# Reordering of the shared and routed FFN units, and a per-batch schedule for the closing sum, layernorm and output

A Trainium2 kernel in raw Bass, reviewed for correctness before it was run.

## The reference

~~~python
import numpy as np
import jax
import jax.numpy as jnp
def _softmax(x, axis=-1):
    return jax.nn.softmax(x, axis=axis)
def _gelu(x):
    return jax.nn.gelu(x, approximate=True)
def _silu(x):
    return jax.nn.silu(x)
def _sigmoid(x):
    return jax.nn.sigmoid(x)
def _layernorm(x, axis=-1, eps=1e-05):
    m = jnp.mean(x, axis=axis, keepdims=True)
    v = jnp.var(x, axis=axis, keepdims=True)
    return (x - m) / jnp.sqrt(v + eps)
def _scatter_add(tgt, idx, src, axis=0):
    return tgt.at[idx].add(src)
def _segment_sum(src, seg, n):
    return jax.ops.segment_sum(src, seg, n)
kernel_name = 'mk_seq_postln_d1_jaxref_r8_0a2040'
def setup_inputs(seed: int=0):
    np.random.seed(seed)
    _w = jnp.asarray
    def _L0_attn_setup():
        import jax, jax.numpy as jnp
        import numpy as np
        N_HEAD = 16
        PAGE_SIZE = 32
        ROPE_THETA = 10000.0
        def _rope_tables(T, D, dtype):
            inv = 1.0 / ROPE_THETA ** (np.arange(0, D, 2, dtype=np.float32) / D)
            ang = np.outer(np.arange(T, dtype=np.float32), inv)
            return (jnp.asarray(np.cos(ang), dtype), jnp.asarray(np.sin(ang), dtype))
        def _apply_rope(x, cos, sin):
            x1 = x[..., 0::2]
            x2 = x[..., 1::2]
            c = cos[None, :, None, :]
            s = sin[None, :, None, :]
            out = jnp.stack([x1 * c - x2 * s, x1 * s + x2 * c], axis=-1)
            return out.reshape(x.shape)
        key = jax.random.key(seed)
        ks = jax.random.split(key, 6)
        B, T, E = (2, 256, 128)
        L = E // 2
        sc = lambda fan: 1.0 / np.sqrt(fan)
        return {'x': jax.random.normal(ks[0], (B, T, E), jnp.float32), 'wq': jax.random.normal(ks[1], (E, E), jnp.float32) * sc(E), 'w_down': jax.random.normal(ks[2], (E, L), jnp.float32) * sc(E), 'wk_up': jax.random.normal(ks[3], (L, E), jnp.float32) * sc(L), 'wv_up': jax.random.normal(ks[4], (L, E), jnp.float32) * sc(L), 'wo': jax.random.normal(ks[5], (E, E), jnp.float32) * sc(E)}
    _L0_attn_in = _L0_attn_setup()
    def _L0_ffn_setup():
        import jax, jax.numpy as jnp
        import numpy as np
        D, H, O, E, TOPK = (128, 512, 128, 8, 2)
        B, S = (4, 128)
        key = jax.random.key(seed)
        ks = jax.random.split(key, 12)
        std = 0.02
        return {'hidden_states': jax.random.normal(ks[0], (B, S, D), dtype=jnp.float32), 'norm_weight': jnp.ones((D,), dtype=jnp.float32), 'router_w': jax.random.normal(ks[1], (E, D), dtype=jnp.float32) * std, 'sw1': jax.random.normal(ks[2], (D, H), dtype=jnp.float32) * (1.0 / np.sqrt(D)), 'sb1': jnp.zeros((H,), dtype=jnp.float32), 'sw2': jax.random.normal(ks[3], (H, O), dtype=jnp.float32) * (1.0 / np.sqrt(H)), 'sb2': jnp.zeros((O,), dtype=jnp.float32), 'ew1': jax.random.normal(ks[4], (E, D, H), dtype=jnp.float32) * (1.0 / np.sqrt(D)), 'eb1': jnp.zeros((E, H), dtype=jnp.float32), 'ew2': jax.random.normal(ks[5], (E, H, O), dtype=jnp.float32) * (1.0 / np.sqrt(H)), 'eb2': jnp.zeros((E, O), dtype=jnp.float32)}
    _L0_ffn_in = _L0_ffn_setup()
    _d = {'L0_attn_x': _L0_attn_in['x'], 'L0_attn_wq': _L0_attn_in['wq'], 'L0_attn_w_down': _L0_attn_in['w_down'], 'L0_attn_wk_up': _L0_attn_in['wk_up'], 'L0_attn_wv_up': _L0_attn_in['wv_up'], 'L0_attn_wo': _L0_attn_in['wo'], 'L0_ffn_norm_weight': _L0_ffn_in['norm_weight'], 'L0_ffn_router_w': _L0_ffn_in['router_w'], 'L0_ffn_sw1': _L0_ffn_in['sw1'], 'L0_ffn_sb1': _L0_ffn_in['sb1'], 'L0_ffn_sw2': _L0_ffn_in['sw2'], 'L0_ffn_sb2': _L0_ffn_in['sb2'], 'L0_ffn_ew1': _L0_ffn_in['ew1'], 'L0_ffn_eb1': _L0_ffn_in['eb1'], 'L0_ffn_ew2': _L0_ffn_in['ew2'], 'L0_ffn_eb2': _L0_ffn_in['eb2']}
    _x0 = _d['L0_attn_x']
    _d['L0_attn_x'] = jax.random.normal(jax.random.fold_in(jax.random.key(seed), 1), (8, 512, 128), dtype=_x0.dtype)
    del _x0
    return _d
def reference(L0_attn_x, L0_attn_wq, L0_attn_w_down, L0_attn_wk_up, L0_attn_wv_up, L0_attn_wo, L0_ffn_norm_weight, L0_ffn_router_w, L0_ffn_sw1, L0_ffn_sb1, L0_ffn_sw2, L0_ffn_sb2, L0_ffn_ew1, L0_ffn_eb1, L0_ffn_ew2, L0_ffn_eb2):
    def _L0_attn_ref(x, wq, w_down, wk_up, wv_up, wo):
        import jax, jax.numpy as jnp
        import numpy as np
        N_HEAD = 16
        PAGE_SIZE = 32
        ROPE_THETA = 10000.0
        def _rope_tables(T, D, dtype):
            inv = 1.0 / ROPE_THETA ** (np.arange(0, D, 2, dtype=np.float32) / D)
            ang = np.outer(np.arange(T, dtype=np.float32), inv)
            return (jnp.asarray(np.cos(ang), dtype), jnp.asarray(np.sin(ang), dtype))
        def _apply_rope(x, cos, sin):
            x1 = x[..., 0::2]
            x2 = x[..., 1::2]
            c = cos[None, :, None, :]
            s = sin[None, :, None, :]
            out = jnp.stack([x1 * c - x2 * s, x1 * s + x2 * c], axis=-1)
            return out.reshape(x.shape)
        B, T, E = x.shape
        H = N_HEAD
        D = E // H
        q = (x @ wq).reshape(B, T, H, D)
        lat = x @ w_down
        k = (lat @ wk_up).reshape(B, T, H, D)
        v = (lat @ wv_up).reshape(B, T, H, D)
        cos, sin = _rope_tables(T, D, x.dtype)
        q = _apply_rope(q, cos, sin)
        k = _apply_rope(k, cos, sin)
        scale = 1.0 / jnp.sqrt(jnp.asarray(D, x.dtype))
        scores = jnp.einsum('bqhd,bkhd->bhqk', q, k) * scale
        pages = jnp.arange(T) // PAGE_SIZE
        allowed = pages[None, :] <= pages[:, None]
        scores = jnp.where(allowed[None, None], scores, jnp.finfo(scores.dtype).min)
        attn = jax.nn.softmax(scores, axis=-1)
        out = jnp.einsum('bhqk,bkhd->bqhd', attn, v).reshape(B, T, E)
        return out @ wo
    def _L0_ffn_ref(hidden_states, norm_weight, router_w, sw1, sb1, sw2, sb2, ew1, eb1, ew2, eb2):
        import jax, jax.numpy as jnp
        import numpy as np
        D, H, O, E, TOPK = (128, 512, 128, 8, 2)
        B, S = (4, 128)
        b, s, d = hidden_states.shape
        var = jnp.mean(jnp.square(hidden_states), axis=-1, keepdims=True)
        normed = hidden_states * jax.lax.rsqrt(var + 1e-08) * norm_weight
        shared = jnp.maximum(normed @ sw1 + sb1, 0.0) @ sw2 + sb2
        flat = normed.reshape(-1, d)
        T = flat.shape[0]
        probs = jax.nn.sigmoid(flat @ router_w.T)
        scores, idx = jax.lax.top_k(probs, TOPK)
        w = scores / (jnp.sum(scores, axis=-1, keepdims=True) + 1e-06)
        comb = jnp.zeros((T, E), dtype=flat.dtype)
        comb = comb.at[jnp.arange(T)[:, None], idx].add(w)
        h = jnp.maximum(jnp.einsum('td,edh->teh', flat, ew1) + eb1[None, :, :], 0.0)
        eo = jnp.einsum('teh,eho->teo', h, ew2) + eb2[None, :, :]
        routed = jnp.einsum('teo,te->to', eo, comb)
        return shared + routed.reshape(b, s, -1)
    x = L0_attn_x
    x = _layernorm(x + _L0_attn_ref(x, L0_attn_wq, L0_attn_w_down, L0_attn_wk_up, L0_attn_wv_up, L0_attn_wo), axis=-1)
    x = _layernorm(x + _L0_ffn_ref(x, L0_ffn_norm_weight, L0_ffn_router_w, L0_ffn_sw1, L0_ffn_sb1, L0_ffn_sw2, L0_ffn_sb2, L0_ffn_ew1, L0_ffn_eb1, L0_ffn_ew2, L0_ffn_eb2), axis=-1)
    return x
_drawn_inputs = setup_inputs
def setup_inputs(seed=0):
    import zlib
    import numpy as np
    out = dict(_drawn_inputs(seed))
    spreads = {'L0_ffn_norm_weight': (1.0, 0.2),
     'L0_ffn_sb1': (0.0, 0.1),
     'L0_ffn_sb2': (0.0, 0.1),
     'L0_ffn_eb1': (0.0, 0.1),
     'L0_ffn_eb2': (0.0, 0.1)}
    factors = {}
    for name, (base, spread) in spreads.items():
        noise = np.random.default_rng([zlib.crc32(name.encode()), seed]).standard_normal(out[name].shape)
        drawn = base * np.exp(spread * noise) if base else spread * noise
        out[name] = jnp.asarray(drawn.astype(out[name].dtype))
    for name, factor in factors.items():
        out[name] = (out[name] * factor).astype(out[name].dtype)
    return out
~~~

## The kernel before

This version passed the check below.

Parts that the change does not touch are left out, as marked.

~~~python
from contextlib import ExitStack
import numpy as np
import concourse.bass as bass
from concourse import mybir
F32 = mybir.dt.float32
BF16 = mybir.dt.bfloat16
F32R = mybir.dt.float32r
U32 = mybir.dt.uint32
ACT = mybir.ActivationFunctionType
ALU = mybir.AluOpType
AXIS_X = mybir.AxisListType.X
P = 128
N_HEAD = 16
PAGE = 32
ROPE_THETA = 10000.0
TOPK = 2
LN_EPS = 1e-5
RMS_EPS = 1e-8
TOPK_EPS = 1e-6
HALF = 64
PARTS = 3
RUNS = [(0, 0, 3), (0, 1, 2), (0, 2, 1)]
MASK_BIG = -1.0e38
class Engine:
    def __init__(self, engine):
        self.engine, self.past = engine, {}
    def wait_ge(self, sem, value):
        if value > self.past.get(sem.name, 0):
            self.past[sem.name] = value
            self.engine.wait_ge(sem, value)
def due(starts, step, offset=0):
    return [b for b, first in starts.items() if first + offset == step]
def build(nc, x, xT_in, wq2, w_downT, wkv_up, wo, norm_weight, router_wT, sw1, sw2, sb2, b1T_in,
          ew1, ew2, eb2, rope_cos, rope_sin, stack_rows, ident_in, ident_bf_in,
          before_in, prior_in, region_in, thresholds_in, upto_in, tile_index_in, token_in, place_in, out):
    B, T, E = x.shape
    L = w_downT.shape[0]
    D = E // N_HEAD
    NE, _, H = ew1.shape
    assert E == P and D == 8 and T == 512
    QT = T // P
    NT = B * QT
    HT = H // P
    NP = N_HEAD // 2
    GH = 4
    NG = N_HEAD // GH
    PPB = P // PAGE
    N_MASK = QT * (PPB - 1)
    ROWS_CONST = PARTS + N_MASK
    ROW_TERM = PARTS
    ROW_MASK = ROW_TERM + D * sum(n for _, _, n in RUNS)
    PIECES = 2 * len(RUNS)
    DEPTH = ROW_MASK + N_MASK
    assert DEPTH <= HALF
    SCALE = 1.0 / float(np.sqrt(D))
    VW = 32
    PAIR = 2 * D
    SLOTS = 10
    LAG = 34
    NSTACK = 3
    FT = 2 * P
    ROWS = NT * P + FT
    N_TILES = NT * P * TOPK // FT + NE - 1
    MAX_E_TILES = NT * P // FT
    N_FULL = -(-((B - 2) * T * TOPK - NE * (FT - 1)) // FT)
    NBUF = 4
    NPROB = 14
    N_SHARED = NT // 2
    ROW_W = E + 4
    GROUPS = B * NG
    PER_B = NG * SLOTS
    PER_H = PER_B // 2
    END = GROUPS * SLOTS + LAG
    PROJECT = {(b, s): PER_B * b + (-52, -39)[s] for b in range(B) for s in range(2)}
    PROJECT[1, 1] = PROJECT[1, 0] + 6
    LOADS = {(b, s): PROJECT[b, s] + 13 for b in range(B) for s in range(2)}
    MAXIMA = {(b, half): PER_B * b + PER_H * (half + 1) for b in range(B) for half in range(2)}
    VALUES = {b: PER_B * b + 14 for b in range(B)}
    BASE = {b: LAG + PER_B * (b + 1) for b in range(B)}
    NAMES = ("heads0", "heads1", "attnT", "wo", "stats0", "stats1", "aggr", "norm", "xn", "token", "xnT", "low",
             "router", "gate", "above", "equal", "earlier", "either", "order", "chosen", "share", "total", "rank",
             "scaled", "row", "rows", "scatter")
    OFFSETS = dict.fromkeys(range(B - 3), (10, 11, 15, 19, 20, 21, 22, 26, 34, 39, 41, 44, 46, 49, 50, 51, 52, 53, 54,
                                           55, 56, 57, 58, 58, 59, 60, 62))
    OFFSETS[B - 3] = (10, 11, 15, 19, 20, 21, 22, 26, 34, 34, 37, 39, 40, 42, 43, 44, 45, 46, 47,
                      48, 49, 50, 50, 51, 52, 53, 54)
    OFFSETS[B - 2] = (7, 8, 11, 13, 14, 14, 15, 16, 21, 21, 24, 25, 26, 28, 29, 29, 30, 30, 31,
                      31, 32, 32, 33, 33, 34, 35, 40)
    OFFSETS[B - 1] = (1, 2, 3, 4, 4, 4, 4, 5, 6, 7, 8, 8, 9, 10, 10, 10, 10, 11, 11,
                      11, 11, 12, 12, 12, 13, 13, 14)
    LATE = (B - 2, B - 1)
    FINISH = {(name, b): BASE[b] + at for b in range(B) for name, at in zip(NAMES, OFFSETS[b], strict=True)}
    SCATTER = {(b, n): FINISH["scatter", b] + (2 * n if b < B - 3 else n)
               for b in range(B) for n in range(TOPK * QT)}
    SPLIT = {e: END + e // 2 for e in range(NE)}
    SPLIT_SHARED = END - PER_B
    CUM_FULL = FINISH["row", B - 3]
    PLAN_FULL, PLAN = END, FINISH["rows", B - 1] + 1
    units = [("shared", m) for m in range(4)]
    for u in range(N_FULL):
        units += [("routed", u)] + ([("shared", 4 + u // 3)] if u % 3 == 2 else [])
    N_EARLY = len(units)
    first_late = len([unit for unit in units if unit[0] == "shared"])
    units += [("routed", u) for u in range(N_FULL, N_TILES)]
    units += [("shared", m) for m in range(first_late, N_SHARED)]
    place_of = {unit: n for n, unit in enumerate(units)}
    N_UNITS = len(units)
    assert N_UNITS == N_SHARED + N_TILES
    SUMS = END + place_of["routed", N_TILES - 1] + 6
    BIAS = {b: END + N_EARLY + 2 + 2 * b for b in range(B)}
    FIRST, LAST = PROJECT[0, 0], SUMS + B + 4
    def unit_at(n):
        return units[n] if 0 <= n < N_UNITS else (None, None)
    def finishing(name, step):
        return [b for b in range(B) if FINISH[name, b] == step]
    def scores_at(step):
        return (*divmod(step - LAG, SLOTS), *divmod(step, SLOTS))
    ring_a, ring_d, tail = {}, {}, {}
    for step in range(FIRST, LAST):
        X, sx, M, s = scores_at(step)
        to_act = [("exp", X * SLOTS + sx)] if 0 <= X < GROUPS else []
        to_dve = [("max", M * SLOTS + s)] if 0 <= M < GROUPS else []
        to_act += [("maxima", b, half) for b, half in due(MAXIMA, step, 6)]
        to_act += [("values", b) for b in due(VALUES, step)]
        to_act += [("fold", 0)] if step == FIRST else []
        for b, s in due(PROJECT, step):
            to_dve += [("plain", b, s), ("swapped", b, s)]
        for c in range(2):
# ... lines 129 to 136 left out
        for key in to_dve:
            ring_d[key] = len(ring_d)
        if step >= END:
            for key in to_act + to_dve:
                tail[key] = len(tail)
    RING_A = len([key for key in ring_a if key not in tail])
    RING_D = len([key for key in ring_d if key not in tail])
    tail_keys = list(tail)
    pooled = {("setup", n): n for n in range(5)}
    for step in range(FIRST, LAST):
        for at, job in ((3, "rope"), (7, "rest1"), (8, "mid"), (9, "low")):
            for b, s in due(PROJECT, step, at):
# ... lines 149 to 160 left out
    with ctx:
        def sb(name, shape, dt=F32, side="left"):
            return ctx.enter_context(nc.sbuf_tensor(name, shape, dt, side=side))
        def sem(name):
            return ctx.enter_context(nc.semaphore(name))
        psum = ctx.enter_context(nc.psum_tensor("psum", [P, 8, 512], F32))
        A_BANKS, D_BANKS, PV_BANK, TURN_BANK, TAIL_BANK = (0, 1, 2, 3), (4, 5, 6), 7, 6, 7
# ... lines 168 to 191 left out
        W = H + HT * E
        Q_WORDS = K_WORDS = NP * T // 2
        S_WORDS = Q_WORDS + K_WORDS
        recycled = sb("recycled", [P, max(2 * S_WORDS, (NE + 1) * W)])
        w_sb = recycled[:, 0:(NE + 1) * W].rearrange("p (f w) -> p f w", w=W)
        FIRST_FFNS = S_WORDS // W
# ... lines 198 to 220 left out
        def asb(name, shape, dt=F32):
            return att.enter_context(nc.sbuf_tensor(name, shape, dt))
# ... lines 223 to 231 left out
        V_BLOCK = GH * VW + PAIR
# ... lines 233 to 273 left out
        scr_qk = nc.dram_tensor("scr_qk", [B, 2, PARTS * P, T], BF16, kind="Internal").ap()
        xs_dram = nc.dram_tensor("xs_dram", [NE * ROWS + FT, ROW_W], F32, kind="Internal").ap()
        ys_dram = nc.dram_tensor("ys_dram", [TOPK * NT * P + NBUF * FT, E], F32, kind="Internal").ap()
        scr_m = nc.dram_tensor("scr_m", [B, 2, PARTS * N_HEAD // 2, T], BF16, kind="Internal").ap()
# ... lines 278 to 309 left out
        N_LATE = 16 * 12
        N_ROWS = 16 * 6
# ... lines 312 to 319 left out
        def full(*key):
            return (s_a_full, ring_a[key] + 1) if key in ring_a else (s_d_full, ring_d[key] + 1)
        def done(*key):
            return (s_a_done, ring_a[key] + 1) if key in ring_a else (s_d_done, ring_d[key] + 1)
        def bank_free(*key):
            if key in tail:
                k = tail[key]
                return done(*tail_keys[k - 1]) if k else (s_outT, 2 * B)
            if key in ring_a:
                return s_a_done, ring_a[key] - len(A_BANKS) + 1
            return s_d_done, ring_d[key] - len(D_BANKS) + 1
        def xn_did(b):
            return (s_xn, 6 * (b - LATE[0]) + 5) if b in LATE else pool_did("xn", b)
        def xn_lo_did(b):
            return (s_xn, 6 * (b - LATE[0]) + 6) if b in LATE else pool_did("xn_lo", b)
        def load_of(b):
            return 16 * 2 * (PIECES + 1) * (b // NSTACK + 1)
# ... lines 337 to 339 left out
            return (G * SLOTS + s) % NPROB
        def pv_of_slot(G, s):
            return 4 * G + 1 + (0 if s < GH else 2 if s < 2 * GH else 3)
        def exp_plan(g, s):
            if s < GH:
                return [(g * GH + (s ^ 1), 0, 0)]
            if s < 2 * GH:
                return [(g * GH + (s - GH ^ 1), 1, 0), (g * GH + (s - GH ^ 1), 3, 3 * P)]
            return [(g * GH + (2 * GH + 1 - s) + 2 * i, 2, 2 * P * i) for i in range(2)]
        def max_plan(g, s):
            if s < GH:
                return [(g * GH + s, 3, 0)]
            if s < 2 * GH:
                return [(g * GH + s - GH, 2, 0), (g * GH + s - GH, 0, 3 * P)]
            return [(g * GH + (s - 2 * GH) + 2 * i, 1, 2 * P * i) for i in range(2)]
        pair_of = lambda m: slice(2 * m, 2 * m + 2)
        rows_of = lambda dram, first: dram[bass.ds(first, FT), :].rearrange("(p j) e -> p j e", p=P)
        def memory_of_attention(engine):
            engine.wait_ge(s_pv, 4 * GROUPS)
            engine.wait_ge(s_mneg, 5 * 2 * B)
            engine.wait_ge(*done("maxima", B - 1, 1))
            engine.wait_ge(*pool_did("low", B - 1, 1))
            for half in range(2):
                engine.wait_ge(s_mst[half], 16 * B)
            for s_ in range(2):
                engine.wait_ge(s_store[s_], 16 * B)
        def slot(s, c):
            return PARTS - 1 - c if s else c
        def stack_piece(b, s, n):
            n, hp = divmod(n, 2)
            first = RUNS[n][s]
# ... lines 371 to 374 left out
        def sync_program():
# ... lines 376 to 378 left out
            def place_rows(i):
                bf = lambda s, first, n: (stack_rows[s, first:first + n, :].bitcast(BF16).unsqueeze(1)
                                          .broadcast_to([n, NP, T]))
                for hp in range(2):
# ... lines 383 to 400 left out
            def load_tile(u):
                full_only = u < N_FULL
                sp.wait_ge(s_table, 1 if full_only else 2)
                row = nc.sync.value_load(table[0:1, 1, u:u + 1], min_val=0, max_val=NE * ROWS)
                if not full_only:
                    sp.wait_ge(s_pad, 16 * (NE + 1))
                for i in range(2):
                    sp.wait_ge(s_scatter[i], 16 * TOPK * QT * (B // 2 - (1 if full_only else 0)))
                if u >= NBUF:
                    sp.wait_ge(s_turn, u - NBUF + 1)
# ... lines 411 to 428 left out
            for step in range(FIRST, LAST):
                for b, half in due(MAXIMA, step, 7):
                    sp.wait_ge(*done("maxima", b, half))
                    dma(scr_m[b, half], mT[half][:, :]).then_inc(s_mst[half], 16)
                    sp.wait_ge(s_mst[half], 16 * (b + 1))
                    sp.wait_ge(*done("max", PER_B * b + PER_H * (half + 1) - 1))
                    for hp in range(2):
                        dma(q_stack[b % NSTACK][HALF * hp:HALF * hp + PARTS, 4 * half:4 * half + 4, :],
# ... lines 437 to 490 left out
            for r in range(NBUF):
                sp.wait_ge(s_ys[r], 16 * 2 * len(range(r, N_TILES, NBUF)))
            sp.wait_ge(s_w2, N_TILES)
            sp.wait_ge(s_wlo, NE)
            for b in range(B):
                for k in range(TOPK):
                    first = k * NT * P + b * T
                    dma(y_pair[:, b, k, :, :],
                        ys_dram[first:first + T, :].rearrange("(q p) e -> p q e", p=P)).then_inc(s_yin[b], 16)
            out_v = out.rearrange("b (q p) e -> b p q e", p=P)
            for b in range(B):
                sp.wait_ge(s_final, QT * (b + 1))
                dma(out_v[b], x_tok[:, b * QT:(b + 1) * QT, :]).then_inc(s_out, 16)
            sp.wait_ge(s_out, 16 * B)
        def tensor_program():
# ... lines 506 to 566 left out
            def project_out(n, w2):
                bank = psum[:, 4 + n % 2, :]
                pe.wait_ge(s_g, 2 * n + 2)
                pe.wait_ge(s_y, n - 1)
                for j in range(2):
                    for t4 in range(HT):
# ... lines 573 to 701 left out
        def scalar_program():
# ... lines 703 to 713 left out
            for step in range(FIRST, LAST):
# ... lines 715 to 779 left out
                for b in finishing("token", step):
                    act.wait_ge(s_late, N_LATE)
                    act.wait_ge(s_scatter[b % 2], 16 * TOPK * QT * (b // 2))
                    activate(xn[b % 2][:, :, E + 1], token[:, b * QT:(b + 1) * QT], ACT.Copy).then_inc(s_token, 1)
                if step == SPLIT_SHARED:
                    act.wait_ge(s_w_shared, 32)
                    act.wait_ge(s_late, N_LATE)
                    activate(w1_shared[:, 0, :], w_sb[:, 0, 0:H], ACT.Copy, scale=nw_col[:, 0:1]).then_inc(s_whi0, 1)
                for e in due(SPLIT, step):
                    act.wait_ge(s_weights, 16 * 2 * NE)
                    memory_of_attention(act)
                    activate(w1_split[:, e, 0, :], w_sb[:, e + 1, 0:H], ACT.Copy, scale=nw_col[:, 0:1]
                             ).then_inc(s_whi, 1)
                n = step - END
                kind, u = unit_at(n + 1)
                if kind == "routed":
                    memory_of_attention(act)
                    act.wait_ge(s_turn, u + 1)
                    if u >= 2:
                        act.wait_ge(s_hid, 2 * (place_of["routed", u - 2] + 1))
                    activate(x_hi[u % 2][:, :], psum[:, TURN_BANK, 0:FT], ACT.Copy
                             ).then_inc(s_xhi, 1)
                kind, u = unit_at(n)
                if kind == "shared":
                    act.wait_ge(*pool_did("low", B - 1, 1))
                    relu(n, lambda t4: b1T[:, t4:t4 + 1])
                if kind == "routed":
                    act.wait_ge(s_table, 1 if u < N_FULL else 2)
                    expert = nc.scalar.value_load(table[0:1, 0, u:u + 1], min_val=0, max_val=NE - 1)
                    relu(n, lambda t4: b1T[:, bass.ds((expert + 1) * HT + t4, 1)])
                b = step - SUMS - 2
                if 0 <= b < B:
                    act.wait_ge(s_frstd, 2 * b + 2)
                    for t in range(b * QT, (b + 1) * QT):
                        activate(x_tok[:, t, :], x_tok[:, t, :], ACT.Identity, bias=f_shift[:, t:t + 1],
                                 scale=f_rstd[:, t:t + 1]).then_inc(s_final, 1)
        def vector_program():
            v = nc.vector
            def plan_full_tiles():
                memory_of_attention(dve)
                n = N_FULL
                index = tile_index[:, 0:n, :]
                per_tile = lambda a: a[:, :].unsqueeze(1).broadcast_to([P, n, NE])
                dve.wait_ge(s_plan, 1)
                v.tensor_tensor(over[:, :, :], cum_full[:, :].unsqueeze(2).broadcast_to([P, NE, MAX_E_TILES]),
                                thresholds[:, :, :], ALU.is_gt).then_inc(s_plan, 1)
                dve.wait_ge(s_plan, 2)
# ... lines 827 to 833 left out
                v.tensor_tensor(passed[:, 0:n, :], index, per_tile(cum), ALU.is_ge).then_inc(s_plan, 1)
                v.tensor_scalar(left[:, :], cum[:, :], float(n), None, ALU.min).then_inc(s_plan, 1)
                dve.wait_ge(s_plan, 6)
                v.tensor_tensor(passed_n[:, 0:n, :], passed[:, 0:n, :], per_tile(n_tiles), ALU.mult).then_inc(s_plan, 1)
# ... lines 838 to 853 left out
            def plan_other_tiles():
# ... lines 855 to 880 left out
                v.tensor_reduce(t_before[:, others], passed_n[:, 0:n, :], AXIS_X, ALU.add).then_inc(s_plan, 1)
                v.tensor_reduce(t_expert[:, others], passed[:, 0:n, :], AXIS_X, ALU.add).then_inc(s_plan, 1)
                dve.wait_ge(s_plan, 26)
                v.scalar_tensor_tensor(out=t_before[:, others], in0=tile_index[:, 0:n, 0], scalar=gone[:, 0:1],
                                       in1=t_before[:, others], op0=ALU.add, op1=ALU.subtract).then_inc(s_plan, 1)
                v.tensor_scalar(t_row[:, others], t_expert[:, others], float(ROWS), None, ALU.mult).then_inc(s_plan, 1)
                v.tensor_scalar(table[:, 0, others], t_expert[:, others], float(NE - 1), None, ALU.min
                                ).then_inc(s_plan, 1)
                dve.wait_ge(s_plan, 29)
                v.scalar_tensor_tensor(out=t_row[:, others], in0=t_before[:, others], scalar=float(FT),
                                       in1=t_row[:, others], op0=ALU.mult, op1=ALU.add).then_inc(s_plan, 1)
                dve.wait_ge(s_plan, 30)
                v.tensor_scalar(table[:, 1, others], t_row[:, others], float(NE * ROWS), None, ALU.min
                                ).then_inc(s_table, 1)
            expert = {}
            tiles_of = lambda b: slice(b * QT, (b + 1) * QT)
            v.memset(pad[:, :, 0:E], 0.0)
            v.memset(pad[:, :, E:E + 1], -1.0)
            v.memset(pad[:, :, E + 2:], 0.0)
            v.memset(pad[:, :, E + 1:E + 2], float(1 << 20)).then_inc(s_padtile, 1)
            v.memset(ones[:, :], 1.0)
            v.memset(chosen[:, 0:QT - 1, :], 0.0)
            for step in range(FIRST, LAST):
                if step == LAG + PER_B + 30:
                    dve.wait_ge(s_late, N_LATE)
                    v.tensor_scalar(rwT[:, :], rwT_raw[:, :], nw_col[:, 0:1], None, ALU.mult)
                    v.tensor_copy(filled[:, :], region[:, :]).then_inc(s_setup, 1)
                    for r in range(NBUF):
                        ins = v.tensor_scalar(spill[:, r, :], place[:, :], float(TOPK * NT * P + FT * r), None,
                                              ALU.add)
                    ins.then_inc(s_spill, 1)
                X, sx, M, s = scores_at(step)
                if 0 <= M < GROUPS:
                    b, g = divmod(M, NG)
                    key = ("max", M * SLOTS + s)
                    bank = bank_of(*key)
                    h = max_plan(g, s)[0][0]
                    dve.wait_ge(*full(*key))
                    if s < GH:
                        ins = v.tensor_reduce(mx[b % 2][:, h, 6:7], bank, AXIS_X, ALU.max)
                    elif s < 2 * GH:
                        ins = v.tensor_reduce(mx[b % 2][:, h, 0:4], bank.rearrange("p (a k) -> p a k", k=P),
                                              AXIS_X, ALU.max)
                    else:
                        ins = v.tensor_reduce(mx[b % 2][:, h:h + 3:2, 4], bank.rearrange("p (h k) -> p h k", h=2),
                                              AXIS_X, ALU.max)
                    ins.then_inc(s_d_done, 1)
                for b, half in due(MAXIMA, step):
                    at = 5 * (2 * b + half)
                    heads = mx[b % 2][:, half * N_HEAD // 2:(half + 1) * N_HEAD // 2, :]
                    m = heads[:, :, 3:7].rearrange("p h q -> p q h")
                    part = lambda c: m_parts[:, :, c * N_HEAD // 2:(c + 1) * N_HEAD // 2]
                    dve.wait_ge(*done("max", PER_B * b + PER_H * (half + 1) - 1))
                    v.tensor_reduce(heads[:, :, 5], heads[:, :, 0:3], AXIS_X, ALU.max).then_inc(s_mneg, 1)
                    dve.wait_ge(s_mneg, at + 1)
                    if b or half:
# ... lines 937 to 968 left out
                for c in range(2):
                    for b in finishing(f"heads{c}", step):
# ... lines 971 to 973 left out
                        if c or b:
                            dve.wait_ge(*(done("heads", b, 0) if c else done("heads", b - 1, 1)))
                        v.reciprocal(rsum[:, :], heads[:, :, D]).then_inc(s_norm, 1)
                        dve.wait_ge(s_norm, 2 * b + c + 1)
# ... lines 978 to 988 left out
                for k in range(2):
                    for b in finishing(f"stats{k}", step):
                        dve.wait_ge(*done("wo", b))
                        if b:
                            dve.wait_ge(*pool_did("norm", b - 1, 5 if b - 1 in LATE else 7))
                            if b - 1 in LATE:
                                dve.wait_ge(s_xn, 6 * (b - 1 - LATE[0]) + 4)
                        for j in (2 * k, 2 * k + 1):
                            v.bn_stats(stats[:, j, :], x_tok[:, b * QT + j, :]).then_inc(s_mom, 1)
                for b in finishing("aggr", step):
                    dve.wait_ge(s_mom, 2 * QT * b + QT)
                    for j in range(QT):
                        v.bn_aggr(moments[:, j, :], stats[:, j, :]).then_inc(s_mom, 1)
                for b in finishing("xn", step):
                    if b in LATE:
# ... lines 1004 to 1010 left out
                        dve.wait_ge(*pool_did("norm", b, 5))
                        dve.wait_ge(s_scatter[b % 2], 16 * TOPK * QT * (b // 2))
                        v.tensor_tensor(xn[b % 2][:, :, 0:E], x_tok[:, b * QT:(b + 1) * QT, :],
                                        rms[:, :].unsqueeze(2).broadcast_to([P, QT, E]), ALU.mult).then_inc(s_xn, 1)
# ... lines 1015 to 1086 left out
                for b in finishing("row", step):
# ... lines 1088 to 1092 left out
                    dve.wait_ge(s_route, 18 * b + 17)
                    v.tensor_reduce(row_f[:, :, :], picked[:, TOPK:, :, :], AXIS_X, ALU.add).then_inc(s_route, 1)
                for b in finishing("rows", step):
                    tiles = slice(b * QT, (b + 1) * QT)
# ... lines 1097 to 1119 left out
                if kind == "routed":
                    dve.wait_ge(s_table, 1 if u < N_FULL else 2)
                    dve.wait_ge(s_wlo, NE)
                    expert[u] = v.value_load(table[0:1, 0, u:u + 1], min_val=0, max_val=NE - 1)
                    if u >= 2:
                        dve.wait_ge(s_hid, 2 * (place_of["routed", u - 2] + 1))
                    v.tensor_copy(w1_cur[u % 2][:, :, :],
                                  w1_split[:, bass.ds(expert[u], 1), :, :].squeeze(1)).then_inc(s_w1, 1)
                kind, u = unit_at(n - 2)
                sums = psum[:, 4 + n % 2, 0:FT].rearrange("p (j e) -> p j e", j=2)
                if kind == "shared":
                    dve.wait_ge(s_o, n - 1)
                    dve.wait_ge(*xn_did(u // 2))
                    if u >= first_late:
                        dve.wait_ge(s_bias, B)
                    v.tensor_tensor(x_tok[:, pair_of(u), :], sums, x_tok[:, pair_of(u), :], ALU.add).then_inc(s_y, 1)
                if kind == "routed":
                    dve.wait_ge(s_o, n - 1)
                    dve.wait_ge(s_b2, 32)
                    dve.wait_ge(s_ys[u % NBUF], 16 * 2 * (u // NBUF))
                    v.tensor_tensor(y_out[u % NBUF][:, :, :], sums,
                                    b2_rows[:, bass.ds(expert[u] + 1, 1), :].broadcast_to([P, 2, E]), ALU.add
                                    ).then_inc(s_y, 1)
                kind, u = unit_at(n + 1)
                if kind == "routed":
# ... lines 1145 to 1147 left out
                kind, u = unit_at(n - 2)
                if kind == "routed":
                    dve.wait_ge(s_y, n - 1)
                    v.tensor_tensor(y_out[u % NBUF][:, :, :], y_out[u % NBUF][:, :, :],
                                    y_share[u % NBUF][:, :].unsqueeze(2).broadcast_to([P, 2, E]), ALU.mult
                                    ).then_inc(s_ready, 1)
                kind, u = unit_at(n)
                if kind == "routed":
                    if u >= 2:
                        dve.wait_ge(s_o, place_of["routed", u - 2] + 1)
                    v.tensor_copy(w2_cur[u % 2][:, :, :],
                                  w_sb[:, bass.ds(expert[u] + 1, 1), H:W].squeeze(1)
                                  .rearrange("p (t o) -> p t o", o=E)).then_inc(s_w2, 1)
                    x_meta = lambda c: x_in[u % NBUF][:, :, E + c]
                    dve.wait_ge(s_xs[u % NBUF], 16 * (u // NBUF + 1))
                    dve.wait_ge(s_meta, 5 * u)
                    v.scalar_tensor_tensor(out=second[:, :], in0=x_meta(0), scalar=t_row[:, u:u + 1],
                                           in1=place[:, :], op0=ALU.subtract, op1=ALU.not_equal
                                           ).then_inc(s_meta, 1)
                    dve.wait_ge(s_meta, 5 * u + 1)
                    dve.wait_ge(s_ready, u - NBUF + 1)
                    dve.wait_ge(s_ys[u % NBUF], 16 * 2 * (u // NBUF))
                    v.scalar_tensor_tensor(out=y_row_f[:, :], in0=second[:, :], scalar=float(NT * P),
                                           in1=x_meta(1), op0=ALU.mult, op1=ALU.add).then_inc(s_meta, 1)
                    v.tensor_tensor(y_share[u % NBUF][:, :], second[:, :], x_meta(3), ALU.mult).then_inc(s_meta, 1)
                    dve.wait_ge(s_meta, 5 * u + 2)
                    dve.wait_ge(s_spill, 1)
                    v.tensor_tensor(y_row[u % NBUF][:, :], y_row_f[:, :], spill[:, u % NBUF, :], ALU.min
                                    ).then_inc(s_meta, 1)
                    dve.wait_ge(s_meta, 5 * u + 3)
                    v.tensor_tensor(y_share[u % NBUF][:, :], y_share[u % NBUF][:, :], x_meta(2), ALU.add
                                    ).then_inc(s_meta, 1)
                i = step - SUMS
                if 0 <= i < B:
                    dve.wait_ge(s_ysum, i + 1)
                    dve.wait_ge(s_y, place_of["shared", 2 * i + 1] + 1)
                    v.tensor_tensor(x_tok[:, tiles_of(i), :], x_tok[:, tiles_of(i), :], y_pair[:, i, 0, :, :],
                                    ALU.add).then_inc(s_comb, 1)
                if 0 <= i - 1 < B:
                    b = i - 1
                    dve.wait_ge(s_comb, 9 * b + 1)
                    for j in range(QT):
                        v.bn_stats(f_stats[:, b % 2, j, :], x_tok[:, b * QT + j, :]).then_inc(s_comb, 1)
                    dve.wait_ge(s_comb, 9 * b + 5 + (i < B))
                    for j in range(QT):
                        v.bn_aggr(f_moments[:, b * QT + j, :], f_stats[:, b % 2, j, :]).then_inc(s_comb, 1)
                    dve.wait_ge(s_comb, 9 * b + 9 + (i < B))
                    v.tensor_scalar(f_rstd[:, tiles_of(b)], f_moments[:, tiles_of(b), 1], LN_EPS, None, ALU.add)
                    v.tensor_scalar(f_shift[:, tiles_of(b)], f_moments[:, tiles_of(b), 0], -1.0, None, ALU.mult
                                    ).then_inc(s_fvar, 1)
        def gpsimd_program():
            g = nc.gpsimd
            for i in range(2):
                pool.wait_ge(s_pool, 2 * i)
                g.memset(v_aug[i][:, :, :], 0.0).then_inc(s_pool, 1)
                pool.wait_ge(s_pool, 2 * i + 1)
                g.memset(v_of[i][:, :, :, :, D:D + 1], 1.0).then_inc(s_pool, 1)
            pool.wait_ge(s_pool, 4)
            g.memset(minus_half[:, :], -0.5).then_inc(s_pool, 1)
            for step in range(FIRST, LAST):
                for b, s_ in due(PROJECT, step, 3):
                    if (b, s_) != (0, 1):
                        pool.wait_ge(s_pool, pooled["rope", b, s_])
                        pool.wait_ge(*done("swapped", b, s_))
                        g.tensor_tensor(turned[s_][:, :], turned[s_][:, :], raw[s_][:, :], ALU.add).then_inc(s_pool, 1)
                for b, s_ in due(PROJECT, step, 7):
                    if (b, s_) != (0, 1):
                        pool.wait_ge(s_pool, pooled["rest1", b, s_])
                        pool.wait_ge(s_high, 2 * b + s_ + 1)
                        g.tensor_tensor(raw[s_][:, :], turned[s_][:, :], parts[s_][:, slot(s_, 0), :], ALU.subtract
                                        ).then_inc(s_pool, 1)
                for b, s_ in due(PROJECT, step, 8):
                    if (b, s_) != (0, 1):
                        pool.wait_ge(s_pool, pooled["mid", b, s_])
                        g.tensor_copy(parts[s_][:, slot(s_, 1), :], raw[s_][:, :]).then_inc(s_pool, 1)
                for b, s_ in due(PROJECT, step, 9):
                    if (b, s_) != (0, 1):
                        pool.wait_ge(s_pool, pooled["low", b, s_])
# ... lines 1226 to 1253 left out
                for b in finishing("xn", step):
                    if b not in LATE:
                        pool.wait_ge(s_pool, pooled["xn", b])
                        pool.wait_ge(s_scatter[b % 2], 16 * TOPK * QT * (b // 2))
                        g.tensor_tensor(xn[b % 2][:, :, 0:E], x_tok[:, b * QT:(b + 1) * QT, :],
                                        rms[:, :].unsqueeze(2).broadcast_to([P, QT, E]), ALU.mult).then_inc(s_pool, 1)
                for b in finishing("low", step):
                    if b not in LATE:
                        flat = lambda a: a[:, b * QT:(b + 1) * QT, :].rearrange("p q t -> p (q t)")
                        pool.wait_ge(s_pool, pooled["xn_lo", b])
                        pool.wait_ge(*done("xnT", b))
                        g.tensor_tensor(flat(xnT_lo), xnT[:, :], flat(xnT_hi).bitcast(F32), ALU.subtract
                                        ).then_inc(s_pool, 1)
                kind, u = unit_at(step - END - 2)
                if kind == "routed":
                    pool.wait_ge(s_ready, u + 1)
                    pool.wait_ge(s_meta, 5 * u + 5)
                    for j in range(2):
                        g.indirect_dma_start(ys_dram, bass.IndirectOffsetOnAxis(y_row[u % NBUF][:, j:j + 1], 0),
                                             y_out[u % NBUF][:, j, :], None).then_inc(s_ys[u % NBUF], 16)
                for n in range(TOPK * QT):
                    for b in range(B):
                        if step == SCATTER[b, n]:
                            j, k = divmod(n, TOPK)
                            pool.wait_ge(s_rows, b + 1)
                            pool.wait_ge(s_token, b + 1)
                            g.indirect_dma_start(
                                xs_dram, bass.IndirectOffsetOnAxis(row_of[:, k, b * QT + j:b * QT + j + 1], 0),
                                xn[b % 2][:, j, :], None).then_inc(s_scatter[b % 2], 16)
                for b in due(BIAS, step):
                    pool.wait_ge(s_pool, len(pooled))
                    pool.wait_ge(s_bias, b)
                    pool.wait_ge(s_y, N_EARLY)
                    pool.wait_ge(*xn_did(b))
                    pool.wait_ge(s_b2, 32)
                    g.tensor_tensor(x_tok[:, b * QT:(b + 1) * QT, :], x_tok[:, b * QT:(b + 1) * QT, :],
                                    b2_rows[:, 0:1, :].broadcast_to([P, QT, E]), ALU.add).then_inc(s_bias, 1)
                i = step - SUMS
                if 0 <= i < B:
                    pool.wait_ge(s_bias, B)
                    pool.wait_ge(s_ysum, i)
                    pool.wait_ge(s_frstd, 2 * (i - 2))
                    pool.wait_ge(s_yin[i], 16 * TOPK)
                    g.tensor_tensor(y_pair[:, i, 0, :, :], y_pair[:, i, 0, :, :], y_pair[:, i, 1, :, :], ALU.add
                                    ).then_inc(s_ysum, 1)
                if 0 <= i - 2 < B:
                    b = i - 2
                    of_b = slice(b * QT, (b + 1) * QT)
                    pool.wait_ge(s_fvar, b + 1)
                    pool.wait_ge(s_ysum, min(i + 1, B))
                    pool.wait_ge(s_frstd, 2 * b)
                    g.tensor_tensor(f_rstd[:, of_b], f_rstd[:, of_b], minus_half[:, :], ALU.pow).then_inc(s_frstd, 1)
                    pool.wait_ge(s_frstd, 2 * b + 1)
                    g.tensor_tensor(f_shift[:, of_b], f_shift[:, of_b], f_rstd[:, of_b], ALU.mult
                                    ).then_inc(s_frstd, 1)
        sync_program()
        tensor_program()
        scalar_program()
        vector_program()
        gpsimd_program()
_INS = ["L0_attn_x", "L0_attn_xT", "L0_attn_wq2", "L0_attn_w_downT", "L0_attn_wkv_up", "L0_attn_wo",
        "L0_ffn_norm_weight", "L0_ffn_router_wT", "L0_ffn_sw1", "L0_ffn_sw2", "L0_ffn_sb2", "L0_ffn_b1T",
        "L0_ffn_ew1", "L0_ffn_ew2", "L0_ffn_eb2"]
def columns(E):
    pair, half, d = np.meshgrid(np.arange(N_HEAD // 2), np.arange(2), np.arange(E // N_HEAD), indexing="ij")
    return (pair * 2 * (E // N_HEAD) + half * (E // N_HEAD) + d).transpose(2, 1, 0).ravel()
def laid_out(inputs):
    x, wq, wk, wo = (inputs[f"L0_attn_{n}"] for n in ("x", "wq", "wk_up", "wo"))
    E = x.shape[2]
# ... lines 1323 to 1334 left out
def shape_constants(T, E, n_expert, n_token):
    D = E // N_HEAD
# ... lines 1337 to 1366 left out
def kernel(**inputs):
# ... lines 1368 to 1373 left out
    def give(name, a):
        a = _np.ascontiguousarray(a)
        arrays[name] = a
        args.append(nc.dram_tensor(name, a.shape, _mybir.dt.from_np(a.dtype), kind="ExternalInput").ap())
# ... lines 1378 to 1380 left out
    B, T, E = inputs["L0_attn_x"].shape
    for i, a in enumerate(shape_constants(T, E, inputs["L0_ffn_ew1"].shape[0], B * T)):
        give(f"const_{i}", a)
    args.append(nc.dram_tensor("out", (B, T, E), F32, kind="ExternalOutput").ap())
# ... lines 1385 to 1388 left out
~~~

## The change

Four more shared-expert units move behind the last routed tile, so routed tiles run earlier and shared matmuls fill the wait for the scattered expert results to come back from DRAM. A new table `FINAL` gives each batch the step at which its summed expert rows are added to `x_tok` and its statistics are taken, never before that batch's last shared unit. The Vector engine now does a batch's add, `bn_stats`, `bn_aggr` and variance preparation in one step. GpSimd sums `y_pair` one batch ahead and keeps fewer waits on its own earlier work.

~~~diff
--- before.py
+++ after.py
@@ -97,19 +97,23 @@
     CUM_FULL = FINISH["row", B - 3]
     PLAN_FULL, PLAN = END, FINISH["rows", B - 1] + 1
     units = [("shared", m) for m in range(4)]
     for u in range(N_FULL):
-        units += [("routed", u)] + ([("shared", 4 + u // 3)] if u % 3 == 2 else [])
+        units += [("routed", u)] + ([("shared", 4)] if u == 8 else [])
     N_EARLY = len(units)
     first_late = len([unit for unit in units if unit[0] == "shared"])
     units += [("routed", u) for u in range(N_FULL, N_TILES)]
     units += [("shared", m) for m in range(first_late, N_SHARED)]
     place_of = {unit: n for n, unit in enumerate(units)}
     N_UNITS = len(units)
     assert N_UNITS == N_SHARED + N_TILES
-    SUMS = END + place_of["routed", N_TILES - 1] + 6
+    SUMS = END + place_of["routed", N_TILES - 1] + 5
+    FINAL = {}
+    for b in range(B):
+        n = place_of["shared", 2 * b + 1]
+        FINAL[b] = max(SUMS + b, END + n + 2 if n >= N_EARLY else 0)
     BIAS = {b: END + N_EARLY + 2 + 2 * b for b in range(B)}
-    FIRST, LAST = PROJECT[0, 0], SUMS + B + 4
+    FIRST, LAST = PROJECT[0, 0], FINAL[B - 1] + 2
     def unit_at(n):
         return units[n] if 0 <= n < N_UNITS else (None, None)
     def finishing(name, step):
         return [b for b in range(B) if FINISH[name, b] == step]
@@ -351,8 +355,9 @@
                 return [(g * GH + s, 3, 0)]
             if s < 2 * GH:
                 return [(g * GH + s - GH, 2, 0), (g * GH + s - GH, 0, 3 * P)]
             return [(g * GH + (s - 2 * GH) + 2 * i, 1, 2 * P * i) for i in range(2)]
+        tiles_of = lambda b: slice(b * QT, (b + 1) * QT)
         pair_of = lambda m: slice(2 * m, 2 * m + 2)
         rows_of = lambda dram, first: dram[bass.ds(first, FT), :].rearrange("(p j) e -> p j e", p=P)
         def memory_of_attention(engine):
             engine.wait_ge(s_pv, 4 * GROUPS)
@@ -806,10 +811,9 @@
                 if kind == "routed":
                     act.wait_ge(s_table, 1 if u < N_FULL else 2)
                     expert = nc.scalar.value_load(table[0:1, 0, u:u + 1], min_val=0, max_val=NE - 1)
                     relu(n, lambda t4: b1T[:, bass.ds((expert + 1) * HT + t4, 1)])
-                b = step - SUMS - 2
-                if 0 <= b < B:
+                for b in due(FINAL, step, 1):
                     act.wait_ge(s_frstd, 2 * b + 2)
                     for t in range(b * QT, (b + 1) * QT):
                         activate(x_tok[:, t, :], x_tok[:, t, :], ACT.Identity, bias=f_shift[:, t:t + 1],
                                  scale=f_rstd[:, t:t + 1]).then_inc(s_final, 1)
@@ -892,9 +896,8 @@
                 dve.wait_ge(s_plan, 30)
                 v.tensor_scalar(table[:, 1, others], t_row[:, others], float(NE * ROWS), None, ALU.min
                                 ).then_inc(s_table, 1)
             expert = {}
-            tiles_of = lambda b: slice(b * QT, (b + 1) * QT)
             v.memset(pad[:, :, 0:E], 0.0)
             v.memset(pad[:, :, E:E + 1], -1.0)
             v.memset(pad[:, :, E + 2:], 0.0)
             v.memset(pad[:, :, E + 1:E + 2], float(1 << 20)).then_inc(s_padtile, 1)
@@ -1176,23 +1179,20 @@
                                     ).then_inc(s_meta, 1)
                     dve.wait_ge(s_meta, 5 * u + 3)
                     v.tensor_tensor(y_share[u % NBUF][:, :], y_share[u % NBUF][:, :], x_meta(2), ALU.add
                                     ).then_inc(s_meta, 1)
-                i = step - SUMS
-                if 0 <= i < B:
-                    dve.wait_ge(s_ysum, i + 1)
-                    dve.wait_ge(s_y, place_of["shared", 2 * i + 1] + 1)
-                    v.tensor_tensor(x_tok[:, tiles_of(i), :], x_tok[:, tiles_of(i), :], y_pair[:, i, 0, :, :],
+                for b in due(FINAL, step):
+                    dve.wait_ge(s_ysum, b + 1)
+                    dve.wait_ge(s_y, place_of["shared", 2 * b + 1] + 1)
+                    v.tensor_tensor(x_tok[:, tiles_of(b), :], x_tok[:, tiles_of(b), :], y_pair[:, b, 0, :, :],
                                     ALU.add).then_inc(s_comb, 1)
-                if 0 <= i - 1 < B:
-                    b = i - 1
                     dve.wait_ge(s_comb, 9 * b + 1)
                     for j in range(QT):
                         v.bn_stats(f_stats[:, b % 2, j, :], x_tok[:, b * QT + j, :]).then_inc(s_comb, 1)
-                    dve.wait_ge(s_comb, 9 * b + 5 + (i < B))
+                    dve.wait_ge(s_comb, 9 * b + 5)
                     for j in range(QT):
                         v.bn_aggr(f_moments[:, b * QT + j, :], f_stats[:, b % 2, j, :]).then_inc(s_comb, 1)
-                    dve.wait_ge(s_comb, 9 * b + 9 + (i < B))
+                    dve.wait_ge(s_comb, 9 * b + 9)
                     v.tensor_scalar(f_rstd[:, tiles_of(b)], f_moments[:, tiles_of(b), 1], LN_EPS, None, ALU.add)
                     v.tensor_scalar(f_shift[:, tiles_of(b)], f_moments[:, tiles_of(b), 0], -1.0, None, ALU.mult
                                     ).then_inc(s_fvar, 1)
         def gpsimd_program():
@@ -1287,22 +1287,17 @@
                     pool.wait_ge(*xn_did(b))
                     pool.wait_ge(s_b2, 32)
                     g.tensor_tensor(x_tok[:, b * QT:(b + 1) * QT, :], x_tok[:, b * QT:(b + 1) * QT, :],
                                     b2_rows[:, 0:1, :].broadcast_to([P, QT, E]), ALU.add).then_inc(s_bias, 1)
-                i = step - SUMS
-                if 0 <= i < B:
+                for b in due(FINAL, step):
                     pool.wait_ge(s_bias, B)
-                    pool.wait_ge(s_ysum, i)
-                    pool.wait_ge(s_frstd, 2 * (i - 2))
-                    pool.wait_ge(s_yin[i], 16 * TOPK)
-                    g.tensor_tensor(y_pair[:, i, 0, :, :], y_pair[:, i, 0, :, :], y_pair[:, i, 1, :, :], ALU.add
-                                    ).then_inc(s_ysum, 1)
-                if 0 <= i - 2 < B:
-                    b = i - 2
-                    of_b = slice(b * QT, (b + 1) * QT)
+                    for i in ((0, 1) if b == 0 else (b + 1,)):
+                        if i < B:
+                            pool.wait_ge(s_yin[i], 16 * TOPK)
+                            g.tensor_tensor(y_pair[:, i, 0, :, :], y_pair[:, i, 0, :, :], y_pair[:, i, 1, :, :],
+                                            ALU.add).then_inc(s_ysum, 1)
+                    of_b = tiles_of(b)
                     pool.wait_ge(s_fvar, b + 1)
-                    pool.wait_ge(s_ysum, min(i + 1, B))
-                    pool.wait_ge(s_frstd, 2 * b)
                     g.tensor_tensor(f_rstd[:, of_b], f_rstd[:, of_b], minus_half[:, :], ALU.pow).then_inc(s_frstd, 1)
                     pool.wait_ge(s_frstd, 2 * b + 1)
                     g.tensor_tensor(f_shift[:, of_b], f_shift[:, of_b], f_rstd[:, of_b], ALU.mult
                                     ).then_inc(s_frstd, 1)
~~~

## The check

The check is the build for the chip, then a run in the instruction-level simulator with its race detector on. The run must end, and the outputs must be finite and agree with the reference within bounds. The ways it can end:

A. it passes
B. a data race: two accesses to the same memory (SBUF, PSUM or DRAM) that nothing orders, a PSUM bank conflict among them
C. a semaphore race: a wait that different increments can meet, or an increment or clear that is not ordered with a wait and can change what the wait sees
D. deadlock or hang: instructions wait on each other for ever, whether the build finds the cycle, the simulator stops, or the run times out
E. NaN or inf turns up in an output or on the way
F. wrong values: finite, but they differ from the reference by more than the check allows
G. a read of memory that was never written or still holds another tile's data, or an access out of bounds
H. the build refuses the kernel: no space, an operand or instruction that the hardware rules do not allow, or a check of the builder such as low-precision accumulation
I. the chip stops the program with an error

## The review, before the run

**Unit order.** With B=8, N_TILES is 39 and N_FULL is 17. The early list is now shared 0–3, routed 0–8, shared 4, routed 9–16, so N_EARLY=22 and `first_late`=5. Routed 17–38 take places 22–43 and shared 5–15 take 44–54. N_UNITS is 55, so the assert holds.

**FINAL.** SUMS is END+48. The steps for b=0..7 are END+48, 49, 50, 51, 52, 53, 54 and 56. Shared 15 at place 54 is added on DVE at END+56, before that step's FINAL block. LAST is END+58, so ACT's `due(FINAL, step, 1)` at END+57 still runs. No two batches share a step.

**Earlier planning.** Routed 17 moves from place 26 to 22. PLAN is END+14 and the last batch's scatters run at END+14..21. Sync may block on them in `load_tile(17)`, but the Pool steps that issue them need only tiles up to 14, which are loaded earlier. No cycle. Long runs of routed units already existed in the late part, so the `u % 2` and `u % NBUF` buffers meet no new pattern in the visible code.

**x_tok.** BIAS runs at END+24..38. It waits for `s_y` ≥ 22, which covers all five early shared adds, and for `xn_did(b)`. Later shared adds wait for `s_bias, B`. Batch 2 is split (unit 4 early, unit 5 late) and both halves are ordered. The FINAL add waits for `s_ysum, b + 1`; Pool reached that sum after `s_bias, B`, so every bias write is ordered. The wait on `place_of["shared", 2 * b + 1] + 1` covers the shared adds. ACT overwrites `x_tok` only after `s_frstd`, which follows `s_fvar` and all the statistics.

**s_comb.** Each batch adds 1+4+4=9, in one block. Waits at 9b+1, 9b+5 and 9b+9 are exact, and dropping `(i < B)` is right because the next batch's add no longer comes in between. `f_stats[:, b % 2]` is rewritten two batches later, after the 9b+9 wait.

**s_ysum.** Pool adds batches 0 and 1 in FINAL[0], then b+1 each time: 8 increments. DVE in FINAL[b] needs b+1, issued before Pool waits for `s_fvar, b + 1`. No cycle. FINAL[7] skips i=8.

**y_pair and DRAM.** The last routed result is scattered at END+45. Sync still waits for every `s_ys`, `s_w2` and `s_wlo` before the loads, and Pool waits for `s_yin[i]`. The waited-on weights suggest that `y_pair` reuses expert-weight memory; late shared units overlapped these loads before too.

**PSUM, numerics.** Output banks follow `n % 2` with `s_o` and `s_y` by place, all independent of the unit's kind. The arithmetic is the same, and `tiles_of` only moves to an outer scope.

**Least trusted place: GpSimd.** Before, every visible GpSimd compute instruction waited for the previous one, even `pool.wait_ge(s_pool, 4)` ahead of an unrelated memset. This version drops `s_ysum, i`, `s_frstd, 2 * (i - 2)`, `s_ysum, min(i + 1, B)` and `s_frstd, 2 * b`. In FINAL[0] two adds raise `s_ysum` back to back while DVE waits for 1. If completions on this engine count as unordered, either add could meet that wait, and `s_frstd` has the same weakness between batches.

The Trainium skill's GPSIMD Engine Reference says consecutive Pool instructions are no barrier between cores. It also says that each core takes instructions in turn and that completion needs all eight. Increments should therefore land in order. The data is safe: the batches are disjoint, the operations are elementwise, and the one true dependence keeps `pool.wait_ge(s_frstd, 2 * b + 1)`. DVE and ACT already rely on in-order increments in the version that passed. What remains is whether the detector is stricter for this engine.

Chances: A 56%, B 6%, C 29%, D 3%, E 1%, F 2%, G 1%, H 1%, I 1%.

Forecast: A.

## The result

The version deadlocked.

~~~text
DeadlockException: Deadlock detected!
simulate(): machine quiescent with 8 timeline(s) still parked — deadlock:
  core 0 I-10585: parked on SemWait { wait: SyncWait { sync_type: semaphore, id: 172, ant_name: Some("x_hi"), wait_mode: sem_ge_imm, wait_value: Some(18), wait_reg: None }, receive_overhead_ns: 7 }
  core 0 I-10587: parked on DeviceAcquire { device: Engine { engine: DVE, component: WAIT_STAGE }, role: OTHER, parts: DeviceParts { mask: 65535, mode: 0 } }
  core 0 I-12545: parked on SemWait { wait: SyncWait { sync_type: semaphore, id: 181, ant_name: Some("y_ready"), wait_mode: sem_ge_imm, wait_value: Some(15), wait_reg: None }, receive_overhead_ns: 8 }
  core 0 I-13171: parked on DeviceAcquire { device: Engine { engine: DVE, component: WAIT_STAGE }, role: OTHER, parts: DeviceParts { mask: 65535, mode: 0 } }
  core 0 I-4465: parked on SemWait { wait: SyncWait { sync_type: semaphore, id: 164, ant_name: Some("xs_in1"), wait_mode: sem_ge_imm, wait_value: Some(80), wait_reg: None }, receive_overhead_ns: 12 }
  core 0 I-7066: parked on SemWait { wait: SyncWait { sync_type: semaphore, id: 171, ant_name: Some("x_turned"), wait_mode: sem_ge_imm, wait_value: Some(18), wait_reg: None }, receive_overhead_ns: 8 }
  core 0 I-7068: parked on DeviceAcquire { device: Engine { engine: Activation, component: WAIT_STAGE }, role: OTHER, parts: DeviceParts { mask: 65535, mode: 0 } }
  core 0 I-778: parked on SemWait { wait: SyncWait { sync_type: semaphore, id: 151, ant_name: Some("scatter1"), wait_mode: sem_ge_imm, wait_value: Some(512), wait_reg: None }, receive_overhead_ns: 0 }
  Core 0: SP waits for PL, PL waits for DVE, DVE waits for ACT, ACT waits for PE, PE waits for SP.
  Core 0: SP is stuck at I-778 (EventSemaphore, just before kernel.py:417): scatter1 (Sem151) is 496 and must be >= 512. PL I-12554 (DMACopy, kernel.py:1280) would add 16, but comes 6 instructions after I-12545, where PL is stuck.
  Core 0: PL is stuck at I-12545 (EventSemaphore, just before kernel.py:1272): y_ready (Sem181) is 14 and must be >= 15. DVE I-10587 (TensorTensor, kernel.py:1154) would add 1, but comes 1 instruction after I-10585, where DVE is stuck; 24 more instructions would add to it.
  Core 0: DVE is stuck at I-10585 (TensorTensor, kernel.py:1149): x_hi (Sem172) is 17 and must be >= 18. ACT I-7066 (Activation, kernel.py:805) would add 1, but ACT is stuck at it; 21 more instructions would add to it.
[cut]
~~~

## The repair

A later version passed the same check. Against the failing version:

~~~diff
--- before.py
+++ after.py
@@ -84,27 +84,27 @@
                                            55, 56, 57, 58, 58, 59, 60, 62))
     OFFSETS[B - 3] = (10, 11, 15, 19, 20, 21, 22, 26, 34, 34, 37, 39, 40, 42, 43, 44, 45, 46, 47,
                       48, 49, 50, 50, 51, 52, 53, 54)
     OFFSETS[B - 2] = (7, 8, 11, 13, 14, 14, 15, 16, 21, 21, 24, 25, 26, 28, 29, 29, 30, 30, 31,
                       31, 32, 32, 33, 33, 34, 35, 40)
     OFFSETS[B - 1] = (1, 2, 3, 4, 4, 4, 4, 5, 6, 7, 8, 8, 9, 10, 10, 10, 10, 11, 11,
                       11, 11, 12, 12, 12, 13, 13, 14)
     LATE = (B - 2, B - 1)
     FINISH = {(name, b): BASE[b] + at for b in range(B) for name, at in zip(NAMES, OFFSETS[b], strict=True)}
-    SCATTER = {(b, n): FINISH["scatter", b] + (2 * n if b < B - 3 else n)
+    SCATTER = {(b, n): FINISH["scatter", b] + (2 * n if b < B - 3 else 2 * n // 3 if b == B - 1 else n)
                for b in range(B) for n in range(TOPK * QT)}
     SPLIT = {e: END + e // 2 for e in range(NE)}
     SPLIT_SHARED = END - PER_B
     CUM_FULL = FINISH["row", B - 3]
     PLAN_FULL, PLAN = END, FINISH["rows", B - 1] + 1
     units = [("shared", m) for m in range(4)]
     for u in range(N_FULL):
-        units += [("routed", u)] + ([("shared", 4)] if u == 8 else [])
+        units += [("routed", u)] + ([("shared", 4), ("shared", 5)] if u == N_FULL - 1 else [])
     N_EARLY = len(units)
     first_late = len([unit for unit in units if unit[0] == "shared"])
     units += [("routed", u) for u in range(N_FULL, N_TILES)]
     units += [("shared", m) for m in range(first_late, N_SHARED)]
     place_of = {unit: n for n, unit in enumerate(units)}
     N_UNITS = len(units)
     assert N_UNITS == N_SHARED + N_TILES
     SUMS = END + place_of["routed", N_TILES - 1] + 5
     FINAL = {}
~~~

## Which parts matter

Each of these was run through the same check:

- only the part of the repair at lines 93 to 93 (from `SCATTER = {(b, n): FINISH["scatter", b] + (2 * n if b < B - 3 else n)`) of the failing version: passed the check
- only the part of the repair at lines 101 to 101 (from `units += [("routed", u)] + ([("shared", 4)] if u == 8 else [])`) of the failing version: passed the check

## Why

The new order of `units` brings routed tile 17 forward to the step that issues the last scatter on which its load depends.

**The numbers.** With B=8, PER_B is 40, so END is 354 and `BASE[7]` is also 354. The last batch's scatters start at END+14, one per step, so n=7 falls at END+21. N_FULL is 17, so tile 17 is the first that needs every scatter. `load_tile(17)` waits for 16·2·4·4 = 512 on each scatter semaphore. The tool shows 496 on `scatter1`, which is 31 of the 32 scatters of the odd batches.

Before the change, nine shared units stood among the early ones and tile 17 had place 26. `unit_at(n + 1)` therefore first reached it on ACT and DVE at END+25, four steps after the last scatter. After the change only five shared units remain early. Tile 17 has place 22 and is reached at END+21. Place 19, which DVE and GpSimd finish in that same step through `unit_at(n - 2)` and `unit_at(step - END - 2)`, holds tile 14.

**The circle at END+21, in code order.**
- GpSimd: `pool.wait_ge(s_ready, u + 1)` for tile 14, value 15, stands before the loop over `SCATTER`. The tool puts the missing scatter "6 instructions after I-12545, where PL is stuck".
- DVE: the `unit_at(n + 1)` block, with its wait for `x_hi` ≥ 18, stands before the multiply by `y_share` that raises `s_ready` to 15. That multiply is "1 instruction after I-10585".
- ACT: the copy into `x_hi` for tile 17 waits behind `act.wait_ge(s_turn, u + 1)`, which is `x_turned` ≥ 18.
- PE: by elimination the parked I-4465 is its wait, on `xs_in1` ≥ 80. By 16·(u//4 + 1) with u % 4 = 1, that is tile 17.
- SP: its wait for `scatter1` ≥ 512 comes before the load of tile 17.

So SP waits for GpSimd, GpSimd for DVE, DVE for ACT, ACT for PE, and PE for SP. Each engine holds the increment that another needs behind its own wait. The remaining counts agree: 24 more `y_ready` increments are tiles 15 to 38, and 21 more `x_hi` increments are tiles 18 to 38.

**The repair.** It has two parts, and each alone passed, so either is enough.
- The `SCATTER` line gives the last batch offsets `2 * n // 3`: 0, 0, 1, 2, 2, 3, 4, 4. Its last scatter is then issued at END+18, three steps before tile 17 is needed.
- The `units` line puts shared 4 and shared 5 after tile 16. Tile 17 moves to place 23 and is first needed at END+22. At END+21, `unit_at(n + 1)` is a shared unit, so DVE meets no `x_hi` wait and reaches the multiply for place 19, now tile 15. The last scatter still goes out at END+21.

Both are cures. They change which instruction comes first in program order, so the circle no longer closes; no check is loosened. The unit order alone leaves a margin of one step.

`FINAL`, the merged closing blocks, the moved `tiles_of` and the GpSimd waits that were dropped have nothing to do with it. The repair leaves them as they are, and the check passed.

**Not settled.** The PE program, parts of the SP loop and the DVE lines holding the `x_hi` wait are left out, so their order rests on the tool's message. Whether adding shared 5 without moving shared 4 is enough was not run. Nor was moving the `SCATTER` loop ahead of the `s_ready` wait.

## On a chip

It would hang on a chip too, since the circle lies in the program order of five engines and no timing opens it. This rests on the code and the tool's chain; the Trainium skill's page "Debugging Trainium Hangs" lists an unsatisfiable set of semaphore waits as a cause of kernel hangs. No chip run is shown.

## The review in hindsight

The review had both decisive numbers: "Routed 17 moves from place 26 to 22" and scatters at "END+14..21". The step that went wrong was "the Pool steps that issue them need only tiles up to 14, which are loaded earlier. No cycle."

It assumed that a tile already loaded could be finished. It did not ask what DVE passes before it raises `s_ready` for tile 14. In the printed code, the `unit_at(n + 1)` block precedes the `unit_at(n - 2)` multiply, and at END+21 those are tile 17 and tile 14. ACT's `x_hi` copy for `unit_at(n + 1)`, with its `s_turn` wait, is printed as well. It also did not turn place 22 into a step: the `unit_at(n + 1)` stage works one step ahead and takes it at END+21.

The DVE wait for `x_hi` itself lies in left-out lines and could only be guessed. The block header, and the fall of the margin from four steps to none, were enough to withhold "No cycle".

The largest doubt, C at 29%, went to the dropped GpSimd waits. The repaired version keeps them dropped and passes. D was given 3%.

## What to carry to other kernels

When work is reordered in a software pipeline built from step offsets, compute for each DRAM round trip the step of the last producer and the step of the first consumer stage, look-ahead included. If the consumer's step is the same as the producer's or earlier, check the order of blocks on every engine, because their waits can close a circle. Follow a wait through what each engine must pass before its increment, not only through the data that the increment needs. Filler units can be the only thing keeping such a distance, so count the margin again when they move.
